# A change to a kernel

A Trainium2 kernel in Tile. Each change is traced through the code before it is run; then its result is given, and at the end why.

## The kernel

This version passes the check below.

~~~python
from contextlib import ExitStack
import concourse.bass as bass
import concourse.tile as tile
from concourse import mybir
from concourse.masks import make_identity
from concourse._compat import with_exitstack
F32 = mybir.dt.float32
AF = mybir.ActivationFunctionType
ALU = mybir.AluOpType
AX = mybir.AxisListType
PSUM = bass.MemoryType.PSUM
DRAM = bass.MemoryType.DRAM
P = 128
L = 512
NL = L // P
DM = 256
NM = DM // P
DI = 512
ND = DI // P
NS = 16
DTR = 16
XW = DTR + 2 * NS
KW = 4
NE = 16
SL = 64
NSL = NE * SL
NSC = NSL // P
FF = 512
NF = FF // P
EPS = 1e-5
LN_1E12 = 27.631021115928547
def row_stats(nc, pool, src, neghalf, tag):
    k = src.shape[1]
    st = pool.tile([P, k, 6], F32, tag=f"{tag}_st", name=f"{tag}_st")
    mv = pool.tile([P, k, 2], F32, tag=f"{tag}_mv", name=f"{tag}_mv")
    rs = pool.tile([P, k], F32, tag=f"{tag}_rs", name=f"{tag}_rs")
    for i in range(k):
        nc.vector.bn_stats(st[:, i, :], src[:, i, :])
        nc.vector.bn_aggr(mv[:, i, :], st[:, i, :])
    nc.gpsimd.tensor_scalar(rs, mv[:, :, 1], EPS, None, ALU.add)
    nc.gpsimd.tensor_tensor(rs, rs, neghalf[:, :k], ALU.pow)
    return mv, rs
def seq_layers(tc, ident, neghalf, a, out):
    nc = tc.nc
    nb = a["x"].shape[0]
    with ExitStack() as ctx:
        drams = ctx.enter_context(tc.tile_pool(name="drams", bufs=1, space=DRAM))
        x1_dram = drams.tile([nb, L, DM], F32, name="x1_dram")
        x2_dram = drams.tile([nb, NM, P, L], F32, name="x2_dram")
        s_dram = drams.tile([nb, NM, P, NSL], F32, name="s_dram")
        e_dram = drams.tile([NE, nb * SL, DM], F32, name="e_dram")
        const = ctx.enter_context(tc.tile_pool(name="m_const", bufs=1))
        p1 = ctx.enter_context(tc.tile_pool(name="m_p1", bufs=1))
        p2 = ctx.enter_context(tc.tile_pool(name="m_p2", bufs=2))
        p3 = ctx.enter_context(tc.tile_pool(name="m_p3", bufs=3))
        dram = ctx.enter_context(tc.tile_pool(name="m_dram", bufs=3, space=DRAM))
        ps = ctx.enter_context(tc.tile_pool(name="m_ps", bufs=3, space=PSUM))
        scan_psum = ctx.enter_context(ExitStack())
        ps_acc = scan_psum.enter_context(tc.tile_pool(name="m_acc", bufs=2, space=PSUM))
        ps_h = scan_psum.enter_context(tc.tile_pool(name="m_h", bufs=3, space=PSUM))
        tail = []
        count = [0]
        def bank(name):
            count[0] += 1
            if tail and count[0] % 8 >= 3:
                return tail[0].tile([P, 512], F32, tag="tps", name=name)
            return ps.tile([P, 512], F32, tag="mps", name=name)
        def load_x(b):
            xt = p2.tile([P, NL, DM], F32, tag="x", name=f"x_{b}")
            nc.sync.dma_start(xt, a["x"][b].rearrange("(c p) d -> p c d", p=P))
            return xt
        xs = {0: load_x(0)}
        inT = const.tile([P, NM, 2 * DI], F32, name="inT")
        nc.sync.dma_start(inT, a["in_projT"].rearrange("(k p) e -> p k e", p=P))
        outT = const.tile([P, ND, DM], F32, name="outT")
        one = const.tile([P, 1], F32, name="one")
        nc.gpsimd.memset(one, 1.0)
        zbias = const.tile([P, 1], F32, name="zbias")
        nc.gpsimd.memset(zbias, LN_1E12 / 2)
        halfI = const.tile([P, P], F32, name="halfI")
        nc.vector.tensor_scalar(halfI, ident, 0.5, None, ALU.mult)
        def channels(src, name):
            t = const.tile([P, src.shape[0] // P], F32, name=name)
            nc.sync.dma_start(t, src.rearrange("(c p) -> p c", p=P))
            return t
        side = []
        for s, m in (("f", ""), ("b", "_b")):
            w = {}
            w["cw"] = const.tile([P, ND, KW], F32, name=f"cw_{s}")
            nc.sync.dma_start(w["cw"], a[f"conv{m}_w"].rearrange("(c p) o j -> p c (o j)", p=P))
            w["cb"] = channels(a[f"conv{m}_b"], f"cb_{s}")
            w["xT"] = const.tile([P, ND, XW], F32, name=f"xpT_{s}")
            nc.sync.dma_start(w["xT"], a[f"x_proj{m}T"].rearrange("(c p) e -> p c e", p=P))
            w["dtT"] = const.tile([DTR, DI], F32, name=f"dtT_{s}")
            nc.sync.dma_start(w["dtT"], a[f"dt_proj{m}T"])
            w["dtb"] = channels(a[f"dt_proj{m}_b"], f"dtb_{s}")
            w["A"] = const.tile([P, ND, NS], F32, name=f"A_{s}")
            nc.sync.dma_start(w["A"], a[f"A{m}_log"].rearrange("(c p) n -> p c n", p=P))
            nc.scalar.activation(w["A"], w["A"], AF.Exp)
            nc.vector.tensor_scalar(w["A"], w["A"], -1.0, None, ALU.mult)
            w["Ah"] = const.tile([P, ND, NS], F32, name=f"Ah_{s}")
            nc.vector.tensor_scalar(w["Ah"], w["A"], 0.5, None, ALU.mult)
            d = channels(a[f"D{m}"], f"D_{s}")
            w["diagD"] = const.tile([P, ND, P], F32, name=f"diagD_{s}")
            for c in range(ND):
                nc.vector.tensor_scalar(w["diagD"][:, c, :], ident, d[:, c : c + 1], None, ALU.mult)
            side.append(w)
        nc.sync.dma_start(outT, a["out_projT"].rearrange("(c p) o -> p c o", p=P))
        def taps(dst, src, w, c, last):
            nc.scalar.activation(dst, src, AF.Identity, scale=w["cw"][:, c, KW - 1 : KW])
            for j in range(1, KW):
                o = last if j == KW - 1 else dst
                nc.vector.scalar_tensor_tensor(
                    o[:, j:], src[:, : L - j], w["cw"][:, c, KW - 1 - j : KW - j], dst[:, j:], ALU.mult, ALU.add
                )
        def project(xT, e, name):
            pp = bank(name)
            for k in range(NM):
                nc.tensor.matmul(
                    pp, inT[:, k, e * P : (e + 1) * P], xT[:, k, :], start=(k == 0), stop=(k == NM - 1)
                )
            return pp
        def prep_forward(b, out):
            xt = xs[b]
            xT = p1.tile([P, NM, L], F32, tag="xT", name=f"xT_{b}")
            for k in range(NM):
                pt = bank(f"ptx_{b}_{k}")
                for lc in range(NL):
                    nc.tensor.transpose(
                        pt[:, lc * P : (lc + 1) * P], xt[:, lc, k * P : (k + 1) * P], ident
                    )
                nc.scalar.copy(xT[:, k, :], pt)
                yield
            xf = p1.tile([P, ND, L], F32, tag="xf", name=f"xf_{b}")
            for c in range(ND):
                pp = project(xT, c, f"pin_{b}_{c}")
                taps(xf[:, c, :], pp, side[0], c, xf[:, c, :])
                yield
            for c in range(ND):
                nc.scalar.activation(xf[:, c, :], xf[:, c, :], AF.Silu, bias=side[0]["cb"][:, c : c + 1])
            yield
            out.update(xT=xT, u=xf)
            yield from project_unit(b, 0, out)
        def turn_back(b, fwd, out):
            xb = p1.tile([P, ND, L], F32, tag="xb", name=f"xb_{b}")
            for c in range(ND):
                pb = bank(f"pb_{b}_{c}")
                taps(pb, fwd["u"][:, c, :], side[1], c, xb[:, c, :])
                nc.scalar.copy(xb[:, c, 0 : KW - 1], pb[:, 0 : KW - 1])
                yield
            out["u"] = xb
        def prep_backward(b, fwd, out):
            xb = out["u"]
            res = p1.tile([P, ND, L], F32, tag="res", name=f"res_{b}")
            for c in range(ND):
                nc.scalar.activation(
                    xb[:, c, :], xb[:, c, :], AF.Silu, bias=side[1]["cb"][:, c : c + 1]
                )
            for c in range(ND):
                pp = project(fwd["xT"], ND + c, f"pres_{b}_{c}")
                nc.scalar.activation(res[:, c, :], pp, AF.Silu)
            yield
            out["res"] = res
            yield from project_unit(b, 1, out)
        def project_unit(b, r, out):
            w = side[r]
            q = f"{b}_{r}"
            px = bank(f"px_{q}")
            for c in range(ND):
                nc.tensor.matmul(
                    px[:XW, :], w["xT"][:, c, :], out["u"][:, c, :], start=(c == 0), stop=(c == ND - 1)
                )
            xd = p2.tile([XW, L], F32, tag="xd", name=f"xd_{q}")
            bc = dram.tile([2, NS, L], F32, tag="bc", name=f"bc_{q}")
            if r == 0:
                nc.scalar.copy(xd, px[:XW, :])
            else:
                nc.scalar.copy(xd[: DTR + NS, :], px[: DTR + NS, :])
                nc.scalar.copy(xd[DTR + NS : XW, :], px[DTR + NS : XW, ::-1])
            nc.sync.dma_start(bc[0], xd[DTR : DTR + NS, :])
            nc.sync.dma_start(bc[1], xd[DTR + NS : XW, :])
            out.update(xd=xd, bc=bc)
            yield
        def prep_pair(b, r, p, v):
            w = side[r]
            pzs = []
            for c in (2 * p, 2 * p + 1):
                q = f"{b}_{r}_{c}"
                pz = bank(f"pz_{q}")
                nc.tensor.matmul(
                    pz, w["dtT"][:, c * P : (c + 1) * P], v["xd"][:DTR, :], start=True, stop=True
                )
                dt = p2.tile([P, L], F32, tag="dt", name=f"dt_{q}", bufs=4)
                nc.scalar.activation(dt, pz, AF.Softplus, bias=w["dtb"][:, c : c + 1])
                nc.scalar.copy(pz, dt)
                pzs.append((c, q, pz, dt))
            for c, q, pz, dt in pzs:
                rr = p2.tile([P, L], F32, tag="rr", name=f"rr_{q}", bufs=4)
                if r == 0:
                    edge, o, i = slice(L - 1, L), rr[:, 0 : L - 1][:, ::-1], pz[:, 1:L][:, ::-1]
                else:
                    edge, o, i = slice(0, 1), rr[:, 1:L], pz[:, 0 : L - 1]
                nc.gpsimd.memset(rr[:, edge], 0.0)
                nc.vector.tensor_tensor_scan(o, one.to_broadcast([P, L - 1]), i, 0.0, ALU.mult, ALU.add)
                du = p2.tile([P, L], F32, tag="du", name=f"du_{q}", bufs=4)
                nc.gpsimd.tensor_tensor(du, dt, v["u"][:, c, :], ALU.mult)
                v[c] = (dt, rr, du)
            yield
        def scan_pair(b, r, p, v, accs, extra, beside):
            w = side[r]
            chunks = (2 * p, 2 * p + 1)
            pending = []
            def add_up(depth):
                while len(pending) > depth:
                    c, n, hc = pending.pop(0)
                    for j in range(2):
                        nc.tensor.matmul(
                            accs[c], halfI, hc[:, j, :], start=(n + j == 0), stop=(n + j == NS - 1)
                        )
                    if n == 0:
                        nc.tensor.matmul(
                            accs[c], w["diagD"][:, c, :], v["u"][:, c, :], start=False, stop=False
                        )
                        if extra is not None:
                            nc.tensor.matmul(accs[c], ident, extra[:, c, :], start=False, stop=False)
            for c in chunks:
                accs[c] = ps_acc.tile([P, L], F32, tag="acc", name=f"acc_{b}_{r}_{c}")
            for n in range(0, NS, 2):
                q = f"{b}_{r}_{p}_{n}"
                bs = p2.tile([P, 2, L], F32, tag="bs", name=f"bs_{q}")
                cs = p2.tile([P, 2, L], F32, tag="cs", name=f"cs_{q}")
                for t, rows in ((bs, v["bc"][0, n : n + 2, :]), (cs, v["bc"][1, n : n + 2, :])):
                    nc.sync.dma_start(t, rows.unsqueeze(0).to_broadcast([P, 2, L]))
                for c in chunks:
                    dt, rr, du = v[c]
                    db = p3.tile([P, 2, L], F32, tag="db", name=f"db_{q}_{c}")
                    nc.gpsimd.tensor_tensor(db, du.unsqueeze(1).to_broadcast([P, 2, L]), bs, ALU.mult)
                    hg = p3.tile([P, 2, L], F32, tag="hg", name=f"hg_{q}_{c}", bufs=4)
                    for j in range(2):
                        s = slice(n + j, n + j + 1)
                        h = ps_h.tile([P, L], F32, tag="h", name=f"h_{q}_{c}_{j}")
                        nc.scalar.activation(h, dt, AF.Exp, scale=w["A"][:, c, s])
                        th = p3.tile([P, L], F32, tag="th", name=f"th_{q}_{c}_{j}")
                        nc.scalar.activation(th, rr, AF.Tanh, bias=zbias, scale=w["Ah"][:, c, s])
                        if r == 0:
                            nc.vector.tensor_tensor_scan(h, h, db[:, j, :], 0.0, ALU.mult, ALU.add)
                        else:
                            nc.vector.tensor_tensor_scan(
                                h[:, ::-1], h[:, ::-1], db[:, j, ::-1], 0.0, ALU.mult, ALU.add
                            )
                        nc.vector.scalar_tensor_tensor(hg[:, j, :], th, 1.0, h, ALU.add, ALU.mult)
                    nc.gpsimd.tensor_tensor(hg, hg, cs, ALU.mult)
                    pending.append((c, n, hg))
                    add_up(1)
                    while beside:
                        if next(beside[0], "end") != "end":
                            break
                        beside.pop(0)
                    work.step()
            add_up(0)
            for g in beside:
                for _ in g:
                    pass
        class Work:
            def __init__(self):
                self.gens, self.left, self.credit = [], 0, 0.0
            def add(self, steps, gen):
                self.gens.append([steps, gen])
            def begin(self, scan_steps):
                self.left = scan_steps
            def step(self):
                self.credit += sum(n for n, _ in self.gens) / max(self.left, 1)
                self.left -= 1
                while self.credit >= 1.0 and self.gens:
                    self.credit -= 1.0
                    self.one()
            def one(self):
                head = self.gens[0]
                if next(head[1], "end") == "end":
                    self.gens.pop(0)
                else:
                    head[0] = max(head[0] - 1, 1)
            def drain(self):
                while self.gens:
                    self.one()
        work = Work()
        seT = const.tile([P, NM, NSL], F32, name="seT")
        gain, shift = channels(a["norm_g"], "norm_g"), channels(a["norm_b"], "norm_b")
        biases = {}
        def moe_setup():
            sg, sb = channels(a["slot_g"], "slot_g"), channels(a["slot_b"], "slot_b")
            scale = const.tile([P, 1], F32, name="scale")
            nc.sync.dma_start(scale, a["scale"].unsqueeze(0).to_broadcast([P, 1]))
            for t in (sg, sb):
                nc.vector.tensor_scalar(t, t, scale, None, ALU.mult)
            se = p1.tile([P, NSC, DM], F32, tag="big", name="se")
            nc.sync.dma_start(se, a["slot_embeds"].rearrange("e (s) d -> (e s) d").rearrange("(c p) d -> p c d", p=P))
            yield
            mv, rs = row_stats(nc, p1, se, neghalf, "se")
            yield
            scaled(se, se, mv, rs, "se")
            yield
            for k in range(NM):
                for h in range(NSC // 4):
                    pt = bank(f"pse_{k}_{h}")
                    for j in range(4):
                        nc.tensor.transpose(
                            pt[:, j * P : (j + 1) * P], se[:, h * 4 + j, k * P : (k + 1) * P], ident
                        )
                    nc.scalar.activation(
                        seT[:, k, h * 512 : (h + 1) * 512], pt, AF.Identity, bias=sb[:, k : k + 1], scale=sg[:, k : k + 1]
                    )
                    yield
            for key in ("bg", "bu"):
                rows = p1.tile([NE * NF, P], F32, tag="et", name=f"{key}_rows", bufs=2)
                nc.sync.dma_start(rows, a[key].rearrange("e (c p) -> (e c) p", p=P))
                pt = bank(f"{key}_ps")
                nc.tensor.transpose(pt[:, : NE * NF], rows, ident[: NE * NF, : NE * NF])
                t = const.tile([P, NE * NF], F32, name=f"{key}_cols")
                nc.scalar.copy(t, pt[:, : NE * NF])
                biases[key] = t
                yield
        def scaled(dst, src, mv, rs, tag):
            k = src.shape[1]
            sh = p2.tile([P, k], F32, tag=f"{tag}_sh", name=f"{tag}_sh")
            nc.vector.scalar_tensor_tensor(sh, mv[:, :, 0], -1.0, rs, ALU.mult, ALU.mult)
            for i in range(k):
                nc.scalar.activation(
                    dst[:, i, :], src[:, i, :], AF.Identity, bias=sh[:, i : i + 1], scale=rs[:, i : i + 1]
                )
        def finish(b, y):
            yield
            yield
            xt = xs.pop(b)
            for h in range(NL // 2):
                po = bank(f"po_{b}_{h}")
                for i in range(2):
                    lc = 2 * h + i
                    for c in range(ND):
                        nc.tensor.matmul(
                            po[:, i * DM : (i + 1) * DM],
                            y[:, c, lc * P : (lc + 1) * P],
                            outT[:, c, :],
                            start=(c == 0),
                            stop=(c == ND - 1),
                        )
                x2 = xt[:, 2 * h : 2 * h + 2, :].rearrange("p c d -> p (c d)")
                nc.vector.tensor_tensor(x2, x2, po, ALU.add)
                yield
            mv, rs = row_stats(nc, p2, xt, neghalf, "m1")
            yield
            scaled(xt, xt, mv, rs, "m1")
            nc.sync.dma_start(x1_dram[b].rearrange("(c p) d -> p c d", p=P), xt)
            r2 = p2.tile([P, NL], F32, tag="m1_r2", name=f"m1_r2_{b}")
            nc.vector.tensor_tensor(r2, mv[:, :, 1], rs, ALU.mult)
            nc.vector.tensor_tensor(r2, r2, rs, ALU.mult)
            nc.gpsimd.tensor_scalar(r2, r2, EPS, None, ALU.add)
            nc.gpsimd.tensor_tensor(r2, r2, neghalf[:, :NL], ALU.pow)
            yield
            xn = p1.tile([P, NL, DM], F32, tag="tok", name=f"xn_{b}")
            for i in range(NL):
                nc.scalar.activation(xn[:, i, :], xt[:, i, :], AF.Identity, scale=r2[:, i : i + 1])
            yield
            x2T = p1.tile([P, NM, L], F32, tag="x2T", name=f"x2T_{b}")
            for k in range(NM):
                pt = bank(f"px2_{b}_{k}")
                for lc in range(NL):
                    nc.tensor.transpose(
                        pt[:, lc * P : (lc + 1) * P], xn[:, lc, k * P : (k + 1) * P], ident
                    )
                nc.scalar.activation(
                    x2T[:, k, :], pt, AF.Identity, bias=shift[:, k : k + 1], scale=gain[:, k : k + 1]
                )
                yield
            nc.sync.dma_start(x2_dram[b].rearrange("k p l -> p k l"), x2T)
            yield from dispatch(b, xn, x2T)
        def dispatch(b, xn, x2T):
            for sc in range(NSC):
                i = f"{b}_{sc}"
                pl = bank(f"pl_{i}")
                for k in range(NM):
                    nc.tensor.matmul(
                        pl, seT[:, k, sc * P : (sc + 1) * P], x2T[:, k, :], start=(k == 0), stop=(k == NM - 1)
                    )
                nm = p3.tile([P, 1], F32, tag="nm", name=f"nm_{i}")
                nc.vector.reduce_max(nm, pl, AX.X, negate=True)
                et = p1.tile([P, L], F32, tag="et", name=f"et_{i}", bufs=2)
                sm = p3.tile([P, 1], F32, tag="sm", name=f"sm_{i}")
                nc.scalar.activation(et, pl, AF.Exp, bias=nm, accum_out=sm)
                nc.vector.reciprocal(sm, sm)
                nc.scalar.activation(et, et, AF.Identity, scale=sm)
                yield
                pt = bank(f"pd_{i}")
                for lc in range(NL):
                    nc.tensor.transpose(pt[:, lc * P : (lc + 1) * P], et[:, lc * P : (lc + 1) * P], ident)
                if sc % 4 == 0:
                    dis = p1.tile([P, NL, 512], F32, tag="big", name=f"dis_{i}")
                nc.scalar.copy(
                    dis[:, :, (sc % 4) * P : (sc % 4 + 1) * P], pt.rearrange("p (l s) -> p l s", s=P)
                )
                yield
                if sc % 4 == 3:
                    h = sc // 4
                    for k in range(NM):
                        pq = bank(f"pq_{i}_{k}")
                        for lc in range(NL):
                            nc.tensor.matmul(
                                pq, xn[:, lc, k * P : (k + 1) * P], dis[:, lc, :], start=(lc == 0), stop=(lc == NL - 1)
                            )
                        sl = p2.tile([P, 512], F32, tag="sl", name=f"sl_{i}_{k}")
                        nc.scalar.activation(
                            sl, pq, AF.Identity, bias=shift[:, k : k + 1], scale=gain[:, k : k + 1]
                        )
                        nc.sync.dma_start(s_dram[b, k, :, h * 512 : (h + 1) * 512], sl)
                        yield
        def experts(g, lo, hi):
            b0, rows = 2 * g, 2 * SL
            needs = []
            for ep in range(lo, hi):
                e0 = 2 * ep
                needs += [("Wg", e0), ("Wg", e0 + 1)]
                for e in (e0, e0 + 1):
                    needs += [("Wu", e), ("Wd", e)]
            got, used = {}, [0]
            def prefetch():
                while len(got) < min(used[0] + 4, len(needs)):
                    key, e = needs[len(got)]
                    t = p2.tile([P, 4 * DM], F32, tag="W", name=f"{key}_{g}_{e}", bufs=4)
                    src = a[key][e]
                    k = src.shape[0] // P
                    t = t.rearrange("p (k f) -> p k f", k=k)
                    nc.sync.dma_start(t, src.rearrange("(k p) f -> p k f", p=P))
                    got[key, e] = t
            def load_slots(ep):
                st = p1.tile([P, NM, 2, 2 * SL], F32, tag="st", name=f"st_{g}_{ep}")
                for k in range(NM):
                    nc.sync.dma_start(
                        st[:, k, :, :],
                        s_dram[b0 : b0 + 2, k, :, ep * 2 * SL : (ep + 1) * 2 * SL].rearrange("b p s -> p b s"),
                    )
                return st
            for ep in range(lo, hi):
                e0 = 2 * ep
                prefetch()
                st = load_slots(ep)
                yield
                hts = []
                for j in range(2):
                    e = e0 + j
                    pg = bank(f"pg_{g}_{e}")
                    for fc in range(NF):
                        for k in range(NM):
                            nc.tensor.matmul(
                                pg[:, fc * P : (fc + 1) * P],
                                got["Wg", e][:, k, fc * P : (fc + 1) * P],
                                st[:, k, :, j * SL : (j + 1) * SL],
                                start=(k == 0),
                                stop=(k == NM - 1),
                            )
                    hts.append((e, j, pg))
                used[0] += 2
                for i, (e, j, pg) in enumerate(hts):
                    ht = p2.tile([P, NF, rows], F32, tag="ht", name=f"ht_{g}_{e}")
                    for fc in range(NF):
                        nc.scalar.activation(
                            ht[:, fc, :],
                            pg[:, fc * P : (fc + 1) * P],
                            AF.Gelu,
                            bias=biases["bg"][:, e * NF + fc : e * NF + fc + 1],
                        )
                    hts[i] = (e, j, ht)
                prefetch()
                yield
                for e, j, ht in hts:
                    bd = p2.tile([P, DM], F32, tag="bd", name=f"bd_{g}_{e}")
                    nc.sync.dma_start(bd, a["bd"][e : e + 1, :].to_broadcast([P, DM]))
                    pu = bank(f"pu_{g}_{e}")
                    for fc in range(NF):
                        for k in range(NM):
                            nc.tensor.matmul(
                                pu[:, fc * P : (fc + 1) * P],
                                got["Wu", e][:, k, fc * P : (fc + 1) * P],
                                st[:, k, :, j * SL : (j + 1) * SL],
                                start=(k == 0),
                                stop=(k == NM - 1),
                            )
                    for fc in range(NF):
                        nc.vector.scalar_tensor_tensor(
                            ht[:, fc, :],
                            pu[:, fc * P : (fc + 1) * P],
                            biases["bu"][:, e * NF + fc : e * NF + fc + 1],
                            ht[:, fc, :],
                            ALU.add,
                            ALU.mult,
                        )
                    used[0] += 1
                    prefetch()
                    yield
                    po = bank(f"peo_{g}_{e}")
                    for fc in range(NF):
                        nc.tensor.matmul(
                            po[:, :DM], ht[:, fc, :], got["Wd", e][:, fc, :], start=(fc == 0), stop=(fc == NF - 1)
                        )
                    eo = p2.tile([P, DM], F32, tag="eo", name=f"eo_{g}_{e}")
                    nc.vector.tensor_tensor(eo, po[:, :DM], bd, ALU.add)
                    nc.sync.dma_start(e_dram[e, b0 * SL : (b0 + 2) * SL, :], eo)
                    used[0] += 1
                    prefetch()
                    yield
        def combine(b):
            eo = p1.tile([P, NSC, DM], F32, tag="big", name=f"ceo_{b}")
            own = e_dram[:, b * SL : (b + 1) * SL, :]
            for j in range(2):
                nc.sync.dma_start(
                    eo[j * SL : (j + 1) * SL, :, :],
                    own.rearrange("(c j) s o -> j s c o", j=2)[j],
                )
            x1 = p1.tile([P, NL, DM], F32, tag="tok", name=f"cx1_{b}")
            nc.sync.dma_start(x1, x1_dram[b].rearrange("(c p) d -> p c d", p=P))
            x2T = p1.tile([P, NM, L], F32, tag="x2T", name=f"cx2T_{b}")
            nc.sync.dma_start(x2T, x2_dram[b].rearrange("k p l -> p k l"))
            yield
            yield
            for lc in range(NL):
                i = f"{b}_{lc}"
                cls = []
                nm = p3.tile([P, 2], F32, tag="cnm", name=f"cnm_{i}")
                for h in range(2):
                    cl = bank(f"cl_{i}_{h}")
                    for k in range(NM):
                        nc.tensor.matmul(
                            cl,
                            x2T[:, k, lc * P : (lc + 1) * P],
                            seT[:, k, h * 512 : (h + 1) * 512],
                            start=(k == 0),
                            stop=(k == NM - 1),
                        )
                    nc.vector.reduce_max(nm[:, h : h + 1], cl, AX.X, negate=True)
                    cls.append(cl)
                nc.vector.tensor_tensor(nm[:, 0:1], nm[:, 0:1], nm[:, 1:2], ALU.min)
                sm = p3.tile([P, 2], F32, tag="csm", name=f"csm_{i}")
                cm = p1.tile([P, NSL], F32, tag="cm", name=f"cm_{i}")
                for h in range(2):
                    nc.scalar.activation(
                        cm[:, h * 512 : (h + 1) * 512], cls[h], AF.Exp, bias=nm[:, 0:1], accum_out=sm[:, h : h + 1]
                    )
                nc.vector.tensor_tensor(sm[:, 0:1], sm[:, 0:1], sm[:, 1:2], ALU.add)
                nc.vector.reciprocal(sm[:, 0:1], sm[:, 0:1])
                yield
                ct = p1.tile([P, NSC, P], F32, tag="ct", name=f"ct_{i}")
                for h in range(NSC // 4):
                    pt = bank(f"ctp_{i}_{h}")
                    for j in range(4):
                        sc = h * 4 + j
                        nc.tensor.transpose(pt[:, j * P : (j + 1) * P], cm[:, sc * P : (sc + 1) * P], ident)
                    nc.scalar.copy(ct[:, 4 * h : 4 * h + 4, :], pt.rearrange("p (c n) -> p c n", n=P))
                yield
                po = bank(f"cpo_{i}")
                for sc in range(NSC):
                    nc.tensor.matmul(
                        po[:, :DM], ct[:, sc, :], eo[:, sc, :], start=(sc == 0), stop=(sc == NSC - 1)
                    )
                nc.vector.scalar_tensor_tensor(
                    x1[:, lc, :], po[:, :DM], sm[:, 0:1], x1[:, lc, :], ALU.mult, ALU.add
                )
                yield
            mv, rs = row_stats(nc, p2, x1, neghalf, "c1")
            yield
            scaled(x1, x1, mv, rs, "c1")
            nc.sync.dma_start(out[b].rearrange("(c p) d -> p c d", p=P), x1)
            yield
        def run(*gens):
            for g in gens:
                for _ in g:
                    pass
        FINISH, COMBINE, PAIR = 31, 16, 6
        fwd = {}
        run(prep_forward(0, fwd), prep_pair(0, 0, 0, fwd))
        work.add(9, moe_setup())
        for b in range(nb):
            bwd, nxt, accs = {}, {}, {}
            if b >= 2 and b % 2 == 0:
                work.add(3 * PAIR, experts(b // 2 - 1, 0, 3))
                if b >= 4:
                    work.add(COMBINE, combine(b - 3))
            if b >= 2 and b % 2 == 1:
                work.add(5 * PAIR, experts(b // 2 - 1, 3, 8))
                work.add(COMBINE, combine(b - 3))
            work.begin(64)
            yf = fwd["u"]
            for p in range(2):
                scan_pair(
                    b, 0, p, fwd, accs, None,
                    [turn_back(b, fwd, bwd), prep_pair(b, 0, 1, fwd)] if p == 0 else [prep_backward(b, fwd, bwd), prep_pair(b, 1, 0, bwd)],
                )
                for c in (2 * p, 2 * p + 1):
                    nc.scalar.copy(yf[:, c, :], accs[c])
            if b + 1 < nb:
                xs[b + 1] = load_x(b + 1)
            y = bwd["res"]
            for p in range(2):
                beside = [prep_pair(b, 1, 1, bwd)]
                if p == 1:
                    beside = [prep_forward(b + 1, nxt), prep_pair(b + 1, 0, 0, nxt)] if b + 1 < nb else []
                scan_pair(b, 1, p, bwd, accs, yf, beside)
                for c in (2 * p, 2 * p + 1):
                    nc.vector.tensor_tensor(y[:, c, :], y[:, c, :], accs[c], ALU.mult)
            work.add(FINISH, finish(b, y))
            fwd = nxt
        scan_psum.close()
        tail.append(ctx.enter_context(tc.tile_pool(name="t_ps", bufs=5, space=PSUM)))
        if nb >= 4:
            work.add(COMBINE, combine(nb - 3))
        work.add(8 * PAIR, experts(nb // 2 - 1, 0, 8))
        work.add(COMBINE, combine(nb - 2))
        work.add(COMBINE, combine(nb - 1))
        work.drain()
@with_exitstack
def seq_postln_kernel(ctx: ExitStack, tc: tile.TileContext, a, out):
    nc = tc.nc
    const = ctx.enter_context(tc.tile_pool(name="const", bufs=1))
    ident = const.tile([P, P], F32, name="ident")
    make_identity(nc, ident)
    neghalf = const.tile([P, NSC], F32, name="neghalf")
    nc.gpsimd.memset(neghalf, -0.5)
    seq_layers(tc, ident, neghalf, a, out)
_ATTN = [
    "x", "conv_w", "conv_b", "dt_proj_b", "A_log", "D",
    "conv_b_w", "conv_b_b", "dt_proj_b_b", "A_b_log", "D_b",
]
_ATTN_T = ["in_proj", "x_proj", "dt_proj", "out_proj", "x_proj_b", "dt_proj_b"]
_FFN = [
    "norm_g", "norm_b", "slot_g", "slot_b", "scale", "slot_embeds", "Wg", "bg", "Wu", "bu", "Wd", "bd",
]
def kernel(**inputs):
    import numpy as _np
    import concourse.bacc as _bacc
    from concourse.bass_utils import run_bass_kernel_spmd as _run
    given = {k: inputs[f"L0_attn_{k}"] for k in _ATTN}
    given |= {f"{k}T": _np.asarray(inputs[f"L0_attn_{k}_w"]).T for k in _ATTN_T}
    given |= {k: inputs[f"L0_ffn_{k}"] for k in _FFN}
    nc = _bacc.Bacc("TRN2", target_bir_lowering=False, num_devices=1)
    arrays, args = {}, {}
    for name, v in given.items():
        v = _np.ascontiguousarray(v)
        arrays[f"in_{name}_dram"] = v
        args[name] = nc.dram_tensor(
            f"in_{name}_dram", v.shape, mybir.dt.from_np(v.dtype), kind="ExternalInput"
        ).ap()
    shape = given["x"].shape
    out = nc.dram_tensor("out_0_dram", shape, F32, kind="ExternalOutput").ap()
    with tile.TileContext(nc) as tc:
        seq_postln_kernel(tc, args, out)
    r = _run(nc, [arrays], core_ids=[0])
    return r.results[0]["out_0_dram"]
~~~

## The check

Each version is built for the chip and then run in the instruction-level simulator with its race detector on. The run must end, and the outputs must be finite and agree with the reference within bounds. A version can fail by a data race, a semaphore race, a deadlock, NaN or inf, wrong values, a read of memory that it has not written, or a refusal by the build. The simulator fills memory that was never written with NaN and refuses most reads of bytes that still belong to an earlier tile. Tile gives a tile its slot at its first write; tiles of one tag take their slots in the order in which the code first writes them, while other ready work may be reordered; a deadlock over slots is found when the kernel is built.

## Change 1, to the kernel above

~~~diff
--- before.py
+++ after.py
@@ -1,4 +1,5 @@
 from contextlib import ExitStack
+from functools import partial
 import concourse.bass as bass
 import concourse.tile as tile
 from concourse import mybir
@@ -19,7 +20,8 @@
 ND = DI // P
 NS = 16
 DTR = 16
-XW = DTR + 2 * NS
+XB, XC = 32, 64
+XW = XC + NS
 KW = 4
 NE = 16
 SL = 64
@@ -73,10 +75,8 @@
         inT = const.tile([P, NM, 2 * DI], F32, name="inT")
         nc.sync.dma_start(inT, a["in_projT"].rearrange("(k p) e -> p k e", p=P))
         outT = const.tile([P, ND, DM], F32, name="outT")
-        one = const.tile([P, 1], F32, name="one")
-        nc.gpsimd.memset(one, 1.0)
-        zbias = const.tile([P, 1], F32, name="zbias")
-        nc.gpsimd.memset(zbias, LN_1E12 / 2)
+        unit = const.tile([XW, 1], F32, name="unit")
+        nc.vector.tensor_copy(unit, ident[:XW, DTR : DTR + 1])
         halfI = const.tile([P, P], F32, name="halfI")
         nc.vector.tensor_scalar(halfI, ident, 0.5, None, ALU.mult)
         def channels(src, name):
@@ -90,10 +90,14 @@
             nc.sync.dma_start(w["cw"], a[f"conv{m}_w"].rearrange("(c p) o j -> p c (o j)", p=P))
             w["cb"] = channels(a[f"conv{m}_b"], f"cb_{s}")
             w["xT"] = const.tile([P, ND, XW], F32, name=f"xpT_{s}")
-            nc.sync.dma_start(w["xT"], a[f"x_proj{m}T"].rearrange("(c p) e -> p c e", p=P))
-            w["dtT"] = const.tile([DTR, DI], F32, name=f"dtT_{s}")
-            nc.sync.dma_start(w["dtT"], a[f"dt_proj{m}T"])
-            w["dtb"] = channels(a[f"dt_proj{m}_b"], f"dtb_{s}")
+            src = a[f"x_proj{m}T"].rearrange("(c p) e -> p c e", p=P)
+            nc.gpsimd.memset(w["xT"], 0.0)
+            nc.sync.dma_start(w["xT"][:, :, :DTR], src[:, :, :DTR])
+            nc.sync.dma_start(w["xT"][:, :, XB : XB + NS], src[:, :, DTR : DTR + NS])
+            nc.sync.dma_start(w["xT"][:, :, XC:XW], src[:, :, DTR + NS :])
+            w["dtT"] = const.tile([DTR + 1, DI], F32, name=f"dtT_{s}")
+            nc.sync.dma_start(w["dtT"][:DTR, :], a[f"dt_proj{m}T"])
+            nc.sync.dma_start(w["dtT"][DTR : DTR + 1, :], a[f"dt_proj{m}_b"].unsqueeze(0))
             w["A"] = const.tile([P, ND, NS], F32, name=f"A_{s}")
             nc.sync.dma_start(w["A"], a[f"A{m}_log"].rearrange("(c p) n -> p c n", p=P))
             nc.scalar.activation(w["A"], w["A"], AF.Exp)
@@ -170,15 +174,15 @@
                 nc.tensor.matmul(
                     px[:XW, :], w["xT"][:, c, :], out["u"][:, c, :], start=(c == 0), stop=(c == ND - 1)
                 )
-            xd = p2.tile([XW, L], F32, tag="xd", name=f"xd_{q}")
+            xd = p1.tile([XW, L], F32, tag="xd", name=f"xd_{q}")
             bc = dram.tile([2, NS, L], F32, tag="bc", name=f"bc_{q}")
             if r == 0:
-                nc.scalar.copy(xd, px[:XW, :])
+                nc.scalar.activation(xd, px[:XW, :], AF.Identity, bias=unit)
             else:
-                nc.scalar.copy(xd[: DTR + NS, :], px[: DTR + NS, :])
-                nc.scalar.copy(xd[DTR + NS : XW, :], px[DTR + NS : XW, ::-1])
-            nc.sync.dma_start(bc[0], xd[DTR : DTR + NS, :])
-            nc.sync.dma_start(bc[1], xd[DTR + NS : XW, :])
+                nc.scalar.activation(xd[: XB + NS, :], px[: XB + NS, :], AF.Identity, bias=unit[: XB + NS])
+                nc.scalar.copy(xd[XC:XW, :], px[XC:XW, ::-1])
+            nc.sync.dma_start(bc[0], xd[XB : XB + NS, :])
+            nc.sync.dma_start(bc[1], xd[XC:XW, :])
             out.update(xd=xd, bc=bc)
             yield
         def prep_pair(b, r, p, v):
@@ -188,50 +192,55 @@
                 q = f"{b}_{r}_{c}"
                 pz = bank(f"pz_{q}")
                 nc.tensor.matmul(
-                    pz, w["dtT"][:, c * P : (c + 1) * P], v["xd"][:DTR, :], start=True, stop=True
-                )
-                dt = p2.tile([P, L], F32, tag="dt", name=f"dt_{q}", bufs=4)
-                nc.scalar.activation(dt, pz, AF.Softplus, bias=w["dtb"][:, c : c + 1])
-                nc.scalar.copy(pz, dt)
-                pzs.append((c, q, pz, dt))
-            for c, q, pz, dt in pzs:
+                    pz, w["dtT"][:, c * P : (c + 1) * P], v["xd"][: DTR + 1, :], start=True, stop=True
+                )
+                pzs.append((c, q, pz))
+            dts = {}
+            for c, q, pz in pzs:
+                dts[c] = dt = p2.tile([P, L], F32, tag="dt", name=f"dt_{q}", bufs=4)
+                nc.scalar.activation(dt, pz, AF.Softplus)
+            for c, q, pz in pzs:
+                dt = dts[c]
                 rr = p2.tile([P, L], F32, tag="rr", name=f"rr_{q}", bufs=4)
                 if r == 0:
-                    edge, o, i = slice(L - 1, L), rr[:, 0 : L - 1][:, ::-1], pz[:, 1:L][:, ::-1]
+                    edge, o, i = slice(L - 1, L), rr[:, 0 : L - 1][:, ::-1], slice(1, L)
+                    ins = [t[:, i][:, ::-1] for t in (dt, pz)]
                 else:
-                    edge, o, i = slice(0, 1), rr[:, 1:L], pz[:, 0 : L - 1]
+                    edge, o, i = slice(0, 1), rr[:, 1:L], slice(0, L - 1)
+                    ins = [t[:, i] for t in (dt, pz)]
                 nc.gpsimd.memset(rr[:, edge], 0.0)
-                nc.vector.tensor_tensor_scan(o, one.to_broadcast([P, L - 1]), i, 0.0, ALU.mult, ALU.add)
+                nc.vector.tensor_tensor_scan(o, ins[0], ins[1], 0.0, ALU.add, ALU.max)
                 du = p2.tile([P, L], F32, tag="du", name=f"du_{q}", bufs=4)
                 nc.gpsimd.tensor_tensor(du, dt, v["u"][:, c, :], ALU.mult)
                 v[c] = (dt, rr, du)
             yield
+        pending = []
+        evictions = []
+        def add_up(depth):
+            while len(pending) > depth:
+                first, last, c, hc, accs, w, u, extra, name = pending.pop(0)
+                if first:
+                    accs[c] = ps_acc.tile([P, L], F32, tag="acc", name=name)
+                for j in range(2):
+                    nc.tensor.matmul(
+                        accs[c], halfI, hc[:, j, :], start=(first and j == 0), stop=(last and j == 1)
+                    )
+                if first:
+                    nc.tensor.matmul(accs[c], w["diagD"][:, c, :], u[:, c, :], start=False, stop=False)
+                    if extra is not None:
+                        nc.tensor.matmul(accs[c], ident, extra[:, c, :], start=False, stop=False)
+        def evict():
+            while evictions:
+                evictions.pop(0)()
         def scan_pair(b, r, p, v, accs, extra, beside):
             w = side[r]
-            chunks = (2 * p, 2 * p + 1)
-            pending = []
-            def add_up(depth):
-                while len(pending) > depth:
-                    c, n, hc = pending.pop(0)
-                    for j in range(2):
-                        nc.tensor.matmul(
-                            accs[c], halfI, hc[:, j, :], start=(n + j == 0), stop=(n + j == NS - 1)
-                        )
-                    if n == 0:
-                        nc.tensor.matmul(
-                            accs[c], w["diagD"][:, c, :], v["u"][:, c, :], start=False, stop=False
-                        )
-                        if extra is not None:
-                            nc.tensor.matmul(accs[c], ident, extra[:, c, :], start=False, stop=False)
-            for c in chunks:
-                accs[c] = ps_acc.tile([P, L], F32, tag="acc", name=f"acc_{b}_{r}_{c}")
             for n in range(0, NS, 2):
                 q = f"{b}_{r}_{p}_{n}"
-                bs = p2.tile([P, 2, L], F32, tag="bs", name=f"bs_{q}")
-                cs = p2.tile([P, 2, L], F32, tag="cs", name=f"cs_{q}")
+                bs = p3.tile([P, 2, L], F32, tag="bs", name=f"bs_{q}")
+                cs = p3.tile([P, 2, L], F32, tag="cs", name=f"cs_{q}")
                 for t, rows in ((bs, v["bc"][0, n : n + 2, :]), (cs, v["bc"][1, n : n + 2, :])):
                     nc.sync.dma_start(t, rows.unsqueeze(0).to_broadcast([P, 2, L]))
-                for c in chunks:
+                for c in (2 * p, 2 * p + 1):
                     dt, rr, du = v[c]
                     db = p3.tile([P, 2, L], F32, tag="db", name=f"db_{q}_{c}")
                     nc.gpsimd.tensor_tensor(db, du.unsqueeze(1).to_broadcast([P, 2, L]), bs, ALU.mult)
@@ -241,7 +250,7 @@
                         h = ps_h.tile([P, L], F32, tag="h", name=f"h_{q}_{c}_{j}")
                         nc.scalar.activation(h, dt, AF.Exp, scale=w["A"][:, c, s])
                         th = p3.tile([P, L], F32, tag="th", name=f"th_{q}_{c}_{j}")
-                        nc.scalar.activation(th, rr, AF.Tanh, bias=zbias, scale=w["Ah"][:, c, s])
+                        nc.scalar.activation(th, rr, AF.Tanh, bias=LN_1E12 / 2, scale=w["Ah"][:, c, s])
                         if r == 0:
                             nc.vector.tensor_tensor_scan(h, h, db[:, j, :], 0.0, ALU.mult, ALU.add)
                         else:
@@ -250,14 +259,14 @@
                             )
                         nc.vector.scalar_tensor_tensor(hg[:, j, :], th, 1.0, h, ALU.add, ALU.mult)
                     nc.gpsimd.tensor_tensor(hg, hg, cs, ALU.mult)
-                    pending.append((c, n, hg))
+                    pending.append((n == 0, n == NS - 2, c, hg, accs, w, v["u"], extra, f"acc_{q}_{c}"))
                     add_up(1)
+                    evict()
                     while beside:
                         if next(beside[0], "end") != "end":
                             break
                         beside.pop(0)
                     work.step()
-            add_up(0)
             for g in beside:
                 for _ in g:
                     pass
@@ -323,7 +332,8 @@
         def scaled(dst, src, mv, rs, tag):
             k = src.shape[1]
             sh = p2.tile([P, k], F32, tag=f"{tag}_sh", name=f"{tag}_sh")
-            nc.vector.scalar_tensor_tensor(sh, mv[:, :, 0], -1.0, rs, ALU.mult, ALU.mult)
+            nc.gpsimd.tensor_tensor(sh, mv[:, :, 0], rs, ALU.mult)
+            nc.gpsimd.tensor_scalar(sh, sh, -1.0, None, ALU.mult)
             for i in range(k):
                 nc.scalar.activation(
                     dst[:, i, :], src[:, i, :], AF.Identity, bias=sh[:, i : i + 1], scale=rs[:, i : i + 1]
@@ -350,10 +360,10 @@
             mv, rs = row_stats(nc, p2, xt, neghalf, "m1")
             yield
             scaled(xt, xt, mv, rs, "m1")
-            nc.sync.dma_start(x1_dram[b].rearrange("(c p) d -> p c d", p=P), xt)
+            nc.scalar.dma_start(x1_dram[b].rearrange("(c p) d -> p c d", p=P), xt)
             r2 = p2.tile([P, NL], F32, tag="m1_r2", name=f"m1_r2_{b}")
-            nc.vector.tensor_tensor(r2, mv[:, :, 1], rs, ALU.mult)
-            nc.vector.tensor_tensor(r2, r2, rs, ALU.mult)
+            nc.gpsimd.tensor_tensor(r2, mv[:, :, 1], rs, ALU.mult)
+            nc.gpsimd.tensor_tensor(r2, r2, rs, ALU.mult)
             nc.gpsimd.tensor_scalar(r2, r2, EPS, None, ALU.add)
             nc.gpsimd.tensor_tensor(r2, r2, neghalf[:, :NL], ALU.pow)
             yield
@@ -372,7 +382,7 @@
                     x2T[:, k, :], pt, AF.Identity, bias=shift[:, k : k + 1], scale=gain[:, k : k + 1]
                 )
                 yield
-            nc.sync.dma_start(x2_dram[b].rearrange("k p l -> p k l"), x2T)
+            nc.scalar.dma_start(x2_dram[b].rearrange("k p l -> p k l"), x2T)
             yield from dispatch(b, xn, x2T)
         def dispatch(b, xn, x2T):
             for sc in range(NSC):
@@ -407,11 +417,11 @@
                             nc.tensor.matmul(
                                 pq, xn[:, lc, k * P : (k + 1) * P], dis[:, lc, :], start=(lc == 0), stop=(lc == NL - 1)
                             )
-                        sl = p2.tile([P, 512], F32, tag="sl", name=f"sl_{i}_{k}")
+                        sl = p1.tile([P, 512], F32, tag="sl", name=f"sl_{i}_{k}")
                         nc.scalar.activation(
                             sl, pq, AF.Identity, bias=shift[:, k : k + 1], scale=gain[:, k : k + 1]
                         )
-                        nc.sync.dma_start(s_dram[b, k, :, h * 512 : (h + 1) * 512], sl)
+                        nc.scalar.dma_start(s_dram[b, k, :, h * 512 : (h + 1) * 512], sl)
                         yield
         def experts(g, lo, hi):
             b0, rows = 2 * g, 2 * SL
@@ -423,9 +433,9 @@
                     needs += [("Wu", e), ("Wd", e)]
             got, used = {}, [0]
             def prefetch():
-                while len(got) < min(used[0] + 4, len(needs)):
+                while len(got) < min(used[0] + 3, len(needs)):
                     key, e = needs[len(got)]
-                    t = p2.tile([P, 4 * DM], F32, tag="W", name=f"{key}_{g}_{e}", bufs=4)
+                    t = p2.tile([P, 4 * DM], F32, tag="W", name=f"{key}_{g}_{e}", bufs=3)
                     src = a[key][e]
                     k = src.shape[0] // P
                     t = t.rearrange("p (k f) -> p k f", k=k)
@@ -508,11 +518,12 @@
                     prefetch()
                     yield
         def combine(b):
-            eo = p1.tile([P, NSC, DM], F32, tag="big", name=f"ceo_{b}")
+            eo = p1.tile([P, NSC, DM + 1], F32, tag="big", name=f"ceo_{b}")
+            nc.gpsimd.memset(eo[:, :, DM : DM + 1], 1.0)
             own = e_dram[:, b * SL : (b + 1) * SL, :]
             for j in range(2):
                 nc.sync.dma_start(
-                    eo[j * SL : (j + 1) * SL, :, :],
+                    eo[j * SL : (j + 1) * SL, :, :DM],
                     own.rearrange("(c j) s o -> j s c o", j=2)[j],
                 )
             x1 = p1.tile([P, NL, DM], F32, tag="tok", name=f"cx1_{b}")
@@ -524,7 +535,7 @@
             for lc in range(NL):
                 i = f"{b}_{lc}"
                 cls = []
-                nm = p3.tile([P, 2], F32, tag="cnm", name=f"cnm_{i}")
+                nm = p3.tile([P, 3], F32, tag="cnm", name=f"cnm_{i}")
                 for h in range(2):
                     cl = bank(f"cl_{i}_{h}")
                     for k in range(NM):
@@ -535,17 +546,13 @@
                             start=(k == 0),
                             stop=(k == NM - 1),
                         )
-                    nc.vector.reduce_max(nm[:, h : h + 1], cl, AX.X, negate=True)
+                    nc.vector.reduce_max(nm[:, h : h + 1], cl, AX.X)
                     cls.append(cl)
-                nc.vector.tensor_tensor(nm[:, 0:1], nm[:, 0:1], nm[:, 1:2], ALU.min)
-                sm = p3.tile([P, 2], F32, tag="csm", name=f"csm_{i}")
+                nc.vector.reduce_max(nm[:, 2:3], nm[:, 0:2], AX.X, negate=True)
+                sm = p3.tile([P, 1], F32, tag="csm", name=f"csm_{i}")
                 cm = p1.tile([P, NSL], F32, tag="cm", name=f"cm_{i}")
                 for h in range(2):
-                    nc.scalar.activation(
-                        cm[:, h * 512 : (h + 1) * 512], cls[h], AF.Exp, bias=nm[:, 0:1], accum_out=sm[:, h : h + 1]
-                    )
-                nc.vector.tensor_tensor(sm[:, 0:1], sm[:, 0:1], sm[:, 1:2], ALU.add)
-                nc.vector.reciprocal(sm[:, 0:1], sm[:, 0:1])
+                    nc.scalar.activation(cm[:, h * 512 : (h + 1) * 512], cls[h], AF.Exp, bias=nm[:, 2:3])
                 yield
                 ct = p1.tile([P, NSC, P], F32, tag="ct", name=f"ct_{i}")
                 for h in range(NSC // 4):
@@ -558,16 +565,17 @@
                 po = bank(f"cpo_{i}")
                 for sc in range(NSC):
                     nc.tensor.matmul(
-                        po[:, :DM], ct[:, sc, :], eo[:, sc, :], start=(sc == 0), stop=(sc == NSC - 1)
+                        po[:, : DM + 1], ct[:, sc, :], eo[:, sc, :], start=(sc == 0), stop=(sc == NSC - 1)
                     )
+                nc.vector.reciprocal(sm, po[:, DM : DM + 1])
                 nc.vector.scalar_tensor_tensor(
-                    x1[:, lc, :], po[:, :DM], sm[:, 0:1], x1[:, lc, :], ALU.mult, ALU.add
+                    x1[:, lc, :], po[:, :DM], sm, x1[:, lc, :], ALU.mult, ALU.add
                 )
                 yield
             mv, rs = row_stats(nc, p2, x1, neghalf, "c1")
             yield
             scaled(x1, x1, mv, rs, "c1")
-            nc.sync.dma_start(out[b].rearrange("(c p) d -> p c d", p=P), x1)
+            nc.scalar.dma_start(out[b].rearrange("(c p) d -> p c d", p=P), x1)
             yield
         def run(*gens):
             for g in gens:
@@ -588,25 +596,31 @@
                 work.add(COMBINE, combine(b - 3))
             work.begin(64)
             yf = fwd["u"]
+            def keep(c, accs=accs, yf=yf):
+                nc.scalar.copy(yf[:, c, :], accs[c])
+            def gate(c, accs=accs, bwd=bwd):
+                y = bwd["res"]
+                nc.vector.tensor_tensor(y[:, c, :], y[:, c, :], accs[c], ALU.mult)
+            def done(b=b, bwd=bwd):
+                work.add(FINISH, finish(b, bwd["res"]))
             for p in range(2):
                 scan_pair(
                     b, 0, p, fwd, accs, None,
                     [turn_back(b, fwd, bwd), prep_pair(b, 0, 1, fwd)] if p == 0 else [prep_backward(b, fwd, bwd), prep_pair(b, 1, 0, bwd)],
                 )
-                for c in (2 * p, 2 * p + 1):
-                    nc.scalar.copy(yf[:, c, :], accs[c])
+                evictions += [partial(keep, c) for c in (2 * p, 2 * p + 1)]
             if b + 1 < nb:
                 xs[b + 1] = load_x(b + 1)
-            y = bwd["res"]
             for p in range(2):
                 beside = [prep_pair(b, 1, 1, bwd)]
                 if p == 1:
                     beside = [prep_forward(b + 1, nxt), prep_pair(b + 1, 0, 0, nxt)] if b + 1 < nb else []
                 scan_pair(b, 1, p, bwd, accs, yf, beside)
-                for c in (2 * p, 2 * p + 1):
-                    nc.vector.tensor_tensor(y[:, c, :], y[:, c, :], accs[c], ALU.mult)
-            work.add(FINISH, finish(b, y))
+                evictions += [partial(gate, c) for c in (2 * p, 2 * p + 1)]
+            evictions.append(done)
             fwd = nxt
+        add_up(0)
+        evict()
         scan_psum.close()
         tail.append(ctx.enter_context(tc.tile_pool(name="t_ps", bufs=5, space=PSUM)))
         if nb >= 4:
~~~

### Trace

1. Hunks in order.
 - `partial` is imported; `XB, XC = 32, 64`, `XW` = 80.
 - `one` and `zbias` go; `unit` [80,1] comes from `ident`.
 - `xT` is zeroed and filled in three parts. `dtT` gains row 16 holding the dt bias.
 - `xd` moves to `p1` (one slot) and its rows move to 0, 32 and 64.
 - `prep_pair` drops the copy into `pz`; the scan becomes add/max.
 - `pending` and `evictions` become shared across `scan_pair` calls; acc tiles are made inside `add_up`.
 - `bs`, `cs` get three slots. Tanh takes a float bias.
 - `scaled` and `r2` arithmetic goes to gpsimd; four stores go to the scalar queue.
 - `sl` goes to one slot, `W` to three with lookahead 3.
 - `combine` gets a ones column and a 3-wide `nm`.
 - The main loop defers `keep`, `gate` and `done`.

2. Does the dt bias reach `pz`? `ident[:XW, DTR : DTR + 1]` is 1 at row 16 and 0 elsewhere. `xT` columns 16..31 are zero, so px row 16 is 0 and `xd` row 16 is 1. The matmul contracts `xd[: DTR + 1]` with 17 rows of `dtT`, giving dt_proj plus bias. For r=1, rows 48..63 of `xd` stay unwritten, but the readers take rows 0..16, 32..47 and 64..79. The new slices of `xd` start at 0, 32 and 64.

3. Is `xd` with one slot overrun? (b,0) is last read by `prep_pair(b,0,1)`, beside scan (b,0,0). The next `xd` is written by `prep_backward`, beside scan (b,0,1). Its last reader is `prep_pair(b,1,1)` beside scan (b,1,0), and the following writer runs beside (b,1,1). Readers precede the successor each time.

4. Does the new scan keep the sum? State is max(dt + state, pz). Softplus is at least its argument and the state is nonnegative, so max selects dt + state up to table error. Only `pz` is in PSUM, which satisfies the one-PSUM-input limit. Slices 1:L reversed and 0:L-1 both have 511 elements, as does `o`.

5. Is `bias=LN_1E12 / 2` legal? The Trainium skill's ScalarE page allows an immediate or a [128,1] pointer as bias. How the builder encodes this float is not printed, so some risk stays.

6. Space. Bytes per partition, small tiles rounded to 32:
 - constants, including `ident`: 34,272
 - `m_p1`: 63,808
 - `m_p2`: 54,144
 - `m_p3`: 59,776
 The sum is 212,000 against about 208 KiB. It fits with about 800 bytes left. The `big` slot is 8 × 257 × 4 = 8,224 in this sum. PSUM is still 3 + 2 + 3 banks.

7. Do deferred accumulators cross over? At the end of scan (0,0,0), `pending` holds (n=14, c=1). In the first trip of scan (0,0,1), c=2 is appended, `add_up(1)` finishes c=1, then `evict()` runs `keep(0)` and `keep(1)`. Only on the second trip is c=2 popped and a new acc tile first written, so both slots have their readers issued. Middle: in scan (0,1,0) the first trip finishes (r=0, c=3) and keeps 2 and 3; `extra[:, 0, :]` is read one trip later, after `keep(0)`. Does `keep` spoil `u` for `turn_back`? That was exhausted by the `while beside` loop of scan (0,0,0). Last: `add_up(0)` and `evict()` run before `scan_psum.close()`. Accumulation is sound, and the `accs=accs, bwd=bwd` defaults bind per batch.

8. Weights with three slots: initial loads are Wg e0, Wg e1, Wu e0. After both Wg, used is 2 and got reaches 5; Wd e0 is present at used 3, Wu e1 at used 4. No weight is used before it is loaded, and each fourth load follows a use.

9. `combine`: `memset` writes column 256 and the DMAs write columns 0..255, so all 257 are written. `po[:, : DM + 1]` is 1,028 bytes, inside a bank. The ones column sums the exponentials; the reciprocal reads it. `nm[:, 2:3]` is the negated maximum of both halves. Gpsimd operands in `scaled` and `r2` are all SBUF.

10. Work-queue order. Formerly `work.add(FINISH, finish(b, y))` ran at the end of batch b. Now `evictions.append(done)` only queues it, and `done` fires in the first `evict()` of scan (b+1,0,0). Is anything added to `work` in between? At the top of batch b+1 stands `work.add(3 * PAIR, experts(b // 2 - 1, 0, 3))`, before `scan_pair` is called.

11. Run it by hand.
 - b=0: `finish(0)` is pending in `evictions`.
 - b=1: the first trip adds `finish(0)`. At the end, `done` for batch 1 is queued.
 - b=2, top: `experts(0, 0, 3)` is appended to `gens`. Then scan (2,0,0), first trip: `evict()` runs `gate(2)`, `gate(3)`, `done`, and `finish(1)` is appended behind it.
 `one()` always takes `self.gens[0]`, so all three expert pairs are traced before the first step of `finish(1)`.

12. What do those experts read? `load_slots` takes `s_dram[b0 : b0 + 2, k, ...]` with b0=0, hence batches 0 and 1. The sole writer of `s_dram[1]` is `dispatch(1, ...)`, reached inside `finish(1)`. Can Tile mend this? It derives dependencies from traced accesses; the later write becomes a write after this read. So the DMA into `st` reads batch 1 slots that nothing has written, and `pg`, Gelu and `e_dram` take them on.

13. Does it depend on batch count? With nb=2 the in-loop branch never runs and the final `evict()` adds `finish(1)` before the tail experts. The input shape is not printed; `b >= 4` and `nb >= 4` branches point to at least four. At b=4 the same happens with `experts(1, 0, 3)` and `finish(3)`.

14. Weighing. Steps 2 to 4 and 6 to 9 close; step 5 leaves a small builder risk. Step 11 is certain on every schedule once nb is at least 4, since it is trace order. The forecast is a read of never-written `s_dram[1]`, which would show as NaN if not refused at the read.

Verdict before the run: it reads memory that it has not written, or goes out of bounds (chance of passing: 12 in 100).

### Result

The version deadlocked.

~~~text
DeadlockException: Deadlock detected!
Tile x_3_4569 (needed by I-4570, InstDMACopy from kernel.py::72) is waiting for a slot of tag 'x' of pool 'm_p2' (bufs=2); all of that tag's slots are held by x_1_1022, x_2_2671.
Tile Wd_0_4_4226 (needed by I-4227, InstDMACopy from kernel.py::442) is waiting for a slot of tag 'W' of pool 'm_p2' (bufs=3); all of that tag's slots are held by Wg_0_4_3990, Wg_0_5_4047, Wu_0_4_4075.
Tile bd_0_6_5611 (needed by I-5612, InstDMACopy from kernel.py::486) is waiting for a slot of tag 'bd' of pool 'm_p2' (bufs=2); all of that tag's slots are held by bd_0_4_4248, bd_0_5_4313.
Tile pres_2_3_4118 (needed by I-4119, InstMatmult from kernel.py::123) is waiting for a slot of tag 'mps' of pool 'm_ps' (bufs=3); all of that tag's slots are held by pres_2_0_4106, pres_2_1_4110, pres_2_2_4114.
Tile res_2_4101 (needed by I-4109, InstActivation from kernel.py::165) is waiting for a slot of tag 'res' of pool 'm_p1' (bufs=1); all of that tag's slots are held by res_1_2253.
Tile rr_3_0_0_5333 (needed by I-5334, InstMemset from kernel.py::211) is waiting for a slot of tag 'rr' of pool 'm_p2' (bufs=4); all of that tag's slots are held by rr_2_1_0_4188, rr_2_1_1_4193, rr_2_1_2_4603, rr_2_1_3_4608.
If the tiles on a line above must be live at the same time, raise bufs= for their tag or give some of them another tag.
  line 666, in kernel: with tile.TileContext(nc) as tc:
~~~

## Trying a fix

Step 11 found the order: `finish(1)` stands behind `experts(0, 0, 3)`. So `res_1` and `x_1` keep their slots; `res_2` waits, `pres_2_0` to `pres_2_2` hold every `mps` bank. `finish` must queue before the next batch's experts; the gates may stay deferred, since `evict()` precedes `work.step()`.

~~~diff
--- before.py
+++ after.py
@@ -618,5 +618,5 @@
                 scan_pair(b, 1, p, bwd, accs, yf, beside)
                 evictions += [partial(gate, c) for c in (2 * p, 2 * p + 1)]
-            evictions.append(done)
+            done()
             fwd = nxt
         add_up(0)
~~~

`done()` only queues the generator. Its first step comes from `work.step()` in the next scan, after `evict()` has traced gates 2 and 3, or from `work.drain()` after the final `evict()`. At batch 2 about 12 queued steps precede `res_2`, while `finish(1)` reads `res_1` within four. No tile grows, so about 800 bytes stay free. What the deadlock may hide is a wrong value from the add/max scan or the float bias; steps 2, 4 and 9 make that unlikely. Chance of passing: 87 in 100.

The patched version passed the check.

The run confirms that queuing `finish` at once clears the deadlock and that no second fault stops the check; the patched version was not run on a chip. It cures the fault and adds no more order than needed. Only the deferral of `done` is given up; `keep` and `gate` stay deferred. The experts could instead be queued after the first `evict()`. No run tested the other hunks alone, so none is proven by itself.

## Why change 1 failed

The deciding rule is the stated one that tiles of a tag are first written in code order: a reader that must take a bank behind the waiting writer cannot free the slot which that writer needs. Here the reader is the `po` matmul of `finish(1)`: its `mps` bank comes after that of `pres_2_3`, and the banks held by `pres_2_0` to `pres_2_2` are freed only by activations that write `res_2`. In the passing kernel, `work.add(FINISH, finish(b, y))` ran before the experts were added, so the opening steps of `finish` came well before the next `prep_backward`.

The same order protected `s_dram`: a dependency follows the traced accesses, so a load traced before its writer does not wait for it. The build stopped before that read could run.

On a chip. The build stops while the instructions are being ordered, so no program exists and nothing reaches a chip.

The trace in hindsight. Steps 10 and 11 found the inverted order. Step 12 then followed only `s_dram`, and step 14 and the verdict forecast its unwritten read as the failure, which is false. The words "certain on every schedule" in step 14 are about the trace order of step 11, and that order is real, but the build stops on the deadlock first.

No step asked which tiles `finish(1)` still holds: `y` is `res`, allocated in `p1` with one slot, and `xt` is `x`, with two. Step 3 checked such a succession for `xd` and step 7 for the acc tiles, but not for `res`, though the `bufs=1` pool and the `prep_backward` call in scan (b,0,1) are both printed. Step 8 closed the `W` slots on trace order without asking whether the readers could get a bank; the message lists `Wd_0_4` waiting.

The second fault, experts reading `s_dram[1]` before `dispatch(1, ...)` writes it, follows from the same code but no run showed it. The patched version queues `finish` first, and so does not have it. The byte totals of step 6 recount to 212,000.

To carry over. When a change delays the queuing of deferred work, check for each tile that work still reads whether its last reader is traced before the first write that needs its slot. If it is not, check whether that reader itself needs a slot that comes free only after the waiting writer; do this as well as following stale data.
